# A change to a kernel

A Trainium2 kernel in raw Bass. Each change is traced through the code before it is run; then its result is given, and at the end why.

## The inputs

The reference program's inputs, by name, type and shape:

~~~text
L0_attn_x: float32 [8, 512, 128]
L0_attn_Wq: float32 [128, 128]
L0_attn_bq: float32 [128]
L0_attn_Wk: float32 [128, 128]
L0_attn_bk: float32 [128]
L0_attn_Wv: float32 [128, 128]
L0_attn_bv: float32 [128]
L0_attn_Wo: float32 [128, 128]
L0_attn_bo: float32 [128]
L0_attn_Wpk: float32 [128, 128]
L0_attn_bpk: float32 [128]
L0_attn_Wpq: float32 [128, 128]
L0_attn_bpq: float32 [128]
L0_attn_rel_emb: float32 [128, 128]
L0_ffn_W_r: float32 [128, 128]
L0_ffn_W_k: float32 [128, 128]
L0_ffn_W_v: float32 [128, 128]
L0_ffn_mu_r: float32 [128]
L0_ffn_mu_k: float32 [128]
L1_attn_Wq: float32 [128, 128]
L1_attn_Wk: float32 [128, 128]
L1_attn_Wv: float32 [128, 128]
L1_attn_u: float32 [16, 8]
L1_attn_v: float32 [16, 8]
L1_attn_Wo: float32 [128, 128]
L1_attn_bo: float32 [128]
L1_ffn_w1_w: float32 [512, 128]
L1_ffn_w1_s: float32 [512]
L1_ffn_w2_w: float32 [512, 128]
L1_ffn_w2_s: float32 [512]
L1_ffn_h1_w: float32 [512, 512]
L1_ffn_h1_s: float32 [512]
L1_ffn_h2_w: float32 [512, 512]
L1_ffn_h2_s: float32 [512]
L1_ffn_w3_w: float32 [128, 512]
L1_ffn_w3_s: float32 [128]
~~~

## The kernel

This version passes the check below. Parts that the changes do not touch are left out, as marked.

~~~python
from contextlib import ExitStack
import concourse.bass as bass
from concourse import mybir
F32 = mybir.dt.float32
BF16 = mybir.dt.bfloat16
U32 = mybir.dt.uint32
ALU = mybir.AluOpType
ACT = mybir.ActivationFunctionType
AX = mybir.AxisListType
B, T, C = 8, 512, 128
H = 16
DH = C // H
NT = T // 128
NHEAD = B * H
SPAN = 64
REL = 2 * SPAN
HID = 512
KH = HID // 128
EPS = 1e-5
Q_PART = [0, 0, 0, 1, 1, 2]
K_PART = [0, 1, 2, 0, 1, 0]
NTERM = len(Q_PART)
TERM_RUNS = [(0, 3, 0), (3, 2, 1), (5, 1, 2)]
# ... lines 24 to 27 left out
KHI, KLO, QLO, QHI = range(4)
GROUP = 4
NG = NHEAD // GROUP
# ... lines 31 to 37 left out
VC = DH + 1
VW = 32
BASE = 32
SCALE = {0: (3 * DH) ** -0.5, 1: DH ** -0.5}
def build(nc, t):
    top = ExitStack()
    with top:
        sems, held = {}, ExitStack()
        def sem(name):
            if name not in sems:
                sems[name] = held.enter_context(nc.semaphore(name))
            return sems[name]
        def start_phase():
            with nc.Block() as block:
                @block.sync
                def _(sp):
                    for handle in sems.values():
                        sp.sem_inc(handle, BASE)
        def end_phase():
            with nc.Block() as block:
                @block.sync
                def _(sp):
                    for handle in sems.values():
                        sp.sem_clear(handle)
            held.close()
            sems.clear()
        bank = [top.enter_context(nc.psum_tensor(f"bank{i}", [128, 512], F32)) for i in range(8)]
        def dram(name, shape, dt):
            return nc.dram_tensor(name, shape, dt, kind="Internal").ap()
        stack = {0: dram("stack0", [B, NTERM, C, 4, T], BF16), 1: dram("stack1", [B, NTERM, C, 4, T], BF16)}
        consts = dram("consts", [H, R0 - SR, 4, T], BF16)
        values = dram("values", [NG, 128, GROUP * NT * VC], F32)
# ... lines 70 to 75 stand in the diff
            with ExitStack() as ctx:
                def sb(name, shape, dt=F32):
                    return ctx.enter_context(nc.sbuf_tensor(name, shape, dt))
                wpk, wpq, relt = sb("wpk", [C, C]), sb("wpq", [C, C]), sb("relt", [C, REL])
                cols = sb("cols", [C, 4])
                sc = sb("sc", [C, 2])
                negblock = sb("negblock", [C, H])
                pk, pq = sb("pk", [C, REL]), sb("pq", [C, REL])
                d = sb("d", [C, 2, REL])
                e = sb("e", [C, REL + 1])
                e1 = sb("e1", [C, REL + 1])
                kc = sb("kc", [H, REL + T])
                parts = [sb(f"dp{i}", [C, 2, REL], BF16) for i in range(3)]
                kparts = [sb(f"kp{i}", [H, REL + T], BF16) for i in range(3)]
                rest, krest = sb("rest", [C, 2, REL]), sb("krest", [H, REL + T])
                ones, zeros = sb("ones", [SR, T], BF16), sb("zeros", [128, T], BF16)
                zf = sb("zf", [128, REL])
                bias = sb("bias", [C, 4])
                s_in, s_ps, s_pk, s_col, s_d = (sem(n) for n in ("tab_in", "tab_ps", "tab_pk", "tab_col", "tab_d"))
                s_e, s_kps, s_kc, s_part, s_out = (sem(n) for n in ("tab_e", "tab_kps", "tab_kc", "tab_part", "tab_out"))
                s_fill = sem("tab_fill")
                start_phase()
                with nc.Block() as block:
                    @block.sync
                    def _(sp):
                        for dst, src in ((wpk, t["WpkT"]), (wpq, t["WpqT"]), (relt, t["relT"]), (negblock, t["negblock"])):
                            sp.dma_start(dst[:, :], src).then_inc(s_in, 16)
                        for i, n in enumerate(("bq", "bk", "bpk", "bpq")):
                            sp.dma_start(cols[:, i:i + 1], t[n]).then_inc(s_in, 16)
                        sp.wait_ge(s_fill, BASE + 3)
                        zeros_of = lambda many, width: bass.AP(zf[:, :].tensor, 0, [[REL, 128], [0, many], [1, width]])
                        for at in (0, SPAN + T):
                            sp.dma_start(shear_a[:, :, at:at + SPAN].rearrange("s p c -> p s c"), zeros_of(4, SPAN)).then_inc(s_out, 16)
                        rows_b = shear_b.rearrange("s (n p) c -> p (s n) c", p=128)
                        for at in (0, 2 * REL):
                            sp.dma_start(rows_b[:, :, at:at + REL], zeros_of(4 * NT, REL)).then_inc(s_out, 16)
# ... lines 112 to 116 left out
                        for i in range(3):
                            sp.dma_start(table[:, SR + i, 0:REL], kparts[i][:, 0:REL]).then_inc(s_out, 16)
                            sp.dma_start(table[:, SR + i, REL:2 * REL], zeros[0:H, 0:REL]).then_inc(s_out, 16)
# ... lines 120 to 127 left out
                    def _(pe):
                        pe.wait_ge(s_in, BASE + 16 * 8)
                        pe.matmul(bank[0][:, 0:REL], wpk[:, :], relt[:, :], start=True, stop=True).then_inc(s_ps, 1)
                        pe.matmul(bank[1][:, 0:REL], wpq[:, :], relt[:, :], start=True, stop=True).then_inc(s_ps, 1)
                        pe.wait_ge(s_e, BASE + 4)
                        pe.matmul(bank[2][0:H, 0:REL + 1], negblock[:, :], e[:, :], start=True, stop=True).then_inc(s_kps, 1)
                    @block.scalar
                    def _(act):
                        act.wait_ge(s_in, BASE + 16 * 8)
                        nc.scalar.activation(sc[:, 0:1], cols[:, 0:1], ACT.Identity, scale=SCALE[0]).then_inc(s_col, 1)
                        nc.scalar.activation(sc[:, 1:2], cols[:, 3:4], ACT.Identity, scale=SCALE[0]).then_inc(s_col, 1)
                        act.wait_ge(s_ps, BASE + 2)
                        nc.scalar.activation(pk[:, :], bank[0][:, 0:REL], ACT.Identity, bias=cols[:, 2:3]).then_inc(s_pk, 1)
                        act.wait_ge(s_col, BASE + 2)
                        nc.scalar.activation(pq[:, :], bank[1][:, 0:REL], ACT.Identity, bias=sc[:, 1:2], scale=SCALE[0]).then_inc(s_pk, 1)
                    @block.vector
                    def _(v):
# ... lines 145 to 178 left out
                wq, wk, wv = sb("wq", [C, C]), sb("wk", [C, C]), sb("wv", [C, C])
# ... lines 180 to 243 left out
                    def _(act):
                        with act.Fori(0, B // 2) as i:
                            for p in range(2):
                                b = 2 * i + p
                                act.wait_ge(p_ps, BASE + 2 * b + 2)
                                act.wait_ge(p_rest, BASE + b - 1)
                                for arr, src, scale in ((QLO, 0, SCALE[0]), (QHI, 0, SCALE[0]), (KLO, 1, 1.0), (KHI, 1, 1.0)):
                                    last = nc.scalar.activation(full[p][:, arr, :], bank[3 * p + src][:, :], ACT.Identity,
                                                                bias=bias[:, arr:arr + 1], scale=scale)
                                last.then_inc(p_full, 1)
                                act.wait_ge(p_full, BASE + b + 1)
                                act.wait_ge(p_out[p], BASE + 16 * n_out * i)
                                nc.scalar.copy(part[p][:, 0, :, :], full[p][:, :, :]).then_inc(p_hi, 1)
# ... lines 257 to 278 left out
        def attention_phase(layer):
# ... lines 280 to 284 left out
            with ExitStack() as ctx:
                def sb(name, shape, dt=F32):
                    return ctx.enter_context(nc.sbuf_tensor(f"a{layer}_{name}", shape, dt))
                def s(name):
                    return sem(f"a{layer}_{name}")
# ... lines 290 to 296 left out
                ident = sb("ident", [128, 128])
# ... lines 298 to 408 left out
                with nc.Block() as block:
# ... lines 410 to 618 left out
                    def exp_tile(act, h, n):
# ... lines 620 to 622 left out
                        score, _ = tile_banks(h, n)
                        nc.scalar.activation(prob[h.slot % 2][:, n, :], score[:, :], ACT.Exp,
                                             bias=negmax[h.slot % 2][:, n:n + 1]).then_inc(exped, 1)
                    def copy_turned(act, h, k):
# ... lines 627 to 629 left out
                        nc.scalar.copy(probt[h.slot][:, k, :], turned_bank[k][:, :]).then_inc(copied, 1)
                    def group_out(act, h):
                        act.wait_ge(pv_mm, BASE + 16 * (h.use(GROUP) + 1))
                        act.wait_ge(out_written, BASE + 16 * h.use(GROUP))
                        nc.scalar.copy(outs[:, :], cbank[:, :]).then_inc(out_copied, 1)
                    def corr_out(act, h):
                        act.wait_ge(corr_mm, BASE + h.n + 1)
                        act.wait_ge(b_written, BASE + 16 * (h.n - 1))
                        nc.scalar.copy(corr[h.slot % 2][:, :, :], corr_bank[:, :].rearrange("p (n r) -> p n r", n=NT)).then_inc(corr_copied, 1)
                    @block.scalar
                    def _(act):
# ... lines 641 to 645 left out
                        def scalar_step(i, j, left, weighed=True):
                            own = Head(i, j)
                            for k in range(NT):
                                if left >= (k + EXP_AHEAD) // NT:
                                    exp_tile(act, *ahead(i, j, k, EXP_AHEAD))
                                copy_turned(act, own, k)
                                if k == 1 and weighed and j % GROUP == GROUP - 1:
                                    group_out(act, Head(i, j - j % GROUP - GROUP))
                            if rel and left >= CORR_AHEAD:
                                corr_out(act, Head(i, j + CORR_AHEAD))
                        for j in range(FIRST):
                            scalar_step(0, j, NHEAD, weighed=False)
                        with act.Fori(0, loops) as i:
                            for j in range(unroll):
                                scalar_step(i, FIRST + j, NHEAD)
# ... lines 661 to 666 stand in the diff
                def sb(name, shape, dt=F32):
                    return ctx.enter_context(nc.sbuf_tensor(f"d{layer}_{name}", shape, dt))
                def s(name):
                    return sem(f"d{layer}_{name}")
                loads = []
                N_FIRST = 3
                def const(name, shape, src, dt=F32):
                    tile = sb(name, shape, dt)
                    loads.append((tile, src))
                    return tile
                ident = const("ident", [128, 128], t["ident"])
                wo = const("wo", [C, C], t["WoT"] if first else t["Wo"])
                bo = const("bo", [128, C], (t["bo"] if first else t["bo1"]).partition_broadcast(128))
                if first:
                    w_r, w_k, w_v = (const(n, [C, C], t[n]) for n in ("W_rT", "W_kT", "W_vT"))
                    mu = const("mu", [C, 2], t["mu"])
                    wq, wqs, wk, wv = (const(n, [C, C], t[n]) for n in ("Wq", "Wq_swap", "Wk", "Wv"))
                    uv = const("uv", [C, 3], t["uv"])
                    trig = const("trig", [C, 4, T], t["trig"])
                    uvs = sb("uvs", [C, 3])
                    xt1 = sb("xt1", [C, 1 + T])
                    delta, xr, xk = sb("delta", [C, T]), sb("xr", [C, T]), sb("xk", [C, T])
                    kr, kact, gate = sb("kr", [C, T]), sb("kact", [C, T]), sb("gate", [128, NT, C])
                    x2 = sb("x2", [128, NT, C])
                    xt2 = sb("xt2", [C, T])
                    full = sb("full", [C, 4, T])
                    qv = sb("qv", [C, 2, T])
                    rot = sb("rot", [C, 4, T])
                    left = sb("left", [C, 4, T])
                    part = sb("part", [C, 3, 4 * T + 2], BF16)
                    vt = sb("vt", [128, H, NT, VC])
                else:
# ... lines 699 to 703 left out
                    xt1 = sb("xt1", [C, 1 + T])
                    silu, ha, hb, hc = (sb(n, [128, KH, T]) for n in ("silu", "ha", "hb", "hc"))
                    x2 = sb("x2", [128, NT, C])
                head_t, sums, head_n = sb("head_t", [C, T]), sb("sums", [C, T]), sb("head_n", [C, T])
                xin, xb, pre1, pre2, x1 = (sb(n, [128, NT, C]) for n in ("xin", "xb", "pre1", "pre2", "x1"))
                x1n = x1 if first else sb("x1n", [128, NT, C])
                stats, mv = sb("stats", [128, NT, 6]), sb("mv", [128, 2, NT, 2])
                veps, rstd, half = sb("veps", [128, NT]), sb("rstd", [128, 2, NT]), sb("half", [128, NT])
                drop = sb("drop", [128, NT, C])
                c_in, late_in, ready, held_off = s("c_in"), s("late_in"), s("ready"), s("held_off")
# ... lines 714 to 764 left out
                with nc.Block() as block:
# ... lines 766 to 786 left out
                        def write_stacks(b):
                            own = bass.ts(b, H)
                            hold(e["vt"], b + 1)
                            sp.dma_start(values[bass.ts(b, H // GROUP)].rearrange("g p c -> p g c"),
                                         vt[:, :, :, :].rearrange("p (g h) n c -> p g (h n c)", h=GROUP)).then_inc(e["vt_written"], 16)
                            hold(e["lo"], b + 1)
                            for first_term, n, q in TERM_RUNS:
                                dst = stack[1][b, first_term:first_term + n].rearrange("j c a t -> c j a t")
                                sp.dma_start(dst[:, :, 0, :], part[:, 0:n, 0:T]).then_inc(e["written"], 16)
                                for a, at in ((1, T), (2, 2 * T), (3, 3 * T + 1)):
                                    same = bass.AP(part[:, :, :].tensor, q * (4 * T + 2) + at, [[3 * (4 * T + 2), C], [0, n], [1, T]])
                                    sp.dma_start(dst[:, :, a, :], same).then_inc(e["written"], 16)
# ... lines 799 to 818 left out
                        def out_product(b):
                            pe.wait_ge(e["normed"], BASE + b + 1)
                            if first:
                                pe.wait_ge(e["sig"], BASE + b)
                            by_token(pe, out_bank, head_n, wo[:, :], e["out_mm"])
# ... lines 824 to 853 left out
                        def hidden(b, m, dst, w, src, ready, event):
                            for k in range(KH):
                                if m == 0:
                                    pe.wait_ge(ready, BASE + KH * b + k + 1)
                                last = pe.matmul(dst[:, :], w[:, k, 128 * m:128 * m + 128], src[:, k, :], start=(k == 0), stop=(k == KH - 1))
                            last.then_inc(event, 1)
# ... lines 860 to 966 left out
                    def _(v):
                        def normalise(b):
                            v.wait_ge(e["head_in"], BASE + 32 * b + 32)
                            v.reciprocal(sums[:, :], sums[:, :]).then_inc(e["recip"], 1)
                            v.wait_ge(e["recip"], BASE + b + 1)
                            v.tensor_tensor(head_n[:, :], head_t[:, :], sums[:, :], ALU.mult).then_inc(e["normed"], 1)
                            v.wait_ge(e["x_in"], BASE + 16 * b + 16)
                            for n in range(NT):
                                last = v.tensor_tensor(xb[:, n, :], xin[:, n, :], bo[:, :], ALU.add)
                            last.then_inc(e["biased"], 1)
                        def residual1(b):
                            v.wait_ge(e["biased"], BASE + b + 1)
                            v.wait_ge(e["out_mm"], BASE + b + 1)
                            v.tensor_tensor(pre1[:, :, :], out_bank[:, :].rearrange("p (n c) -> p n c", n=NT), xb[:, :, :],
                                            ALU.add).then_inc(e["summed"], 1)
                            v.wait_ge(e["summed"], BASE + b + 1)
                            statistics(v, b, pre1, 1)
# ... lines 984 to 993 left out
                            v.tensor_scalar(kr[:, :], ffn_k_bank[:, :], 0.0, None, ALU.max).then_inc(e["kr"], 1)
# ... lines 995 to 1009 left out
                        def rows2(b):
                            v.wait_ge(e["f_stored"], BASE + 16 * b)
                            rows(v, b, pre2, x2, 2)
# ... lines 1013 to 1017 left out
                        def step0(b, more, load):
# ... lines 1019 to 1021 left out
                            v.wait_ge(e["v_mm"], BASE + b + 1)
# ... lines 1023 to 1026 left out
                            last.then_inc(e["vt"], 1)
                            v.wait_ge(e["qk"], BASE + b + 1)
                            v.tensor_tensor(rot[:, 0, :], qv[:, 0, :], trig[:, 0, :], ALU.mult)
                            v.tensor_tensor(rot[:, 2, :], qv[:, 0, :], trig[:, 2, :], ALU.mult).then_inc(e["r2"], 1)
# ... lines 1031 to 1035 left out
                            v.tensor_tensor(full[:, 3, :], rot[:, 2, :], rot[:, 3, :], ALU.add).then_inc(e["rot"], 1)
# ... lines 1037 to 1041 left out
                            v.tensor_tensor(lf, flat, part[:, 0, 0:4 * T], ALU.subtract).then_inc(e["left"], 1)
                            if more:
                                relu(b + 1)
                            v.wait_ge(e["left"], BASE + b + 1)
                            v.tensor_copy(part[:, 1, 0:4 * T], lf).then_inc(e["mid"], 1)
                            v.wait_ge(e["mid"], BASE + b + 1)
                            v.tensor_tensor(part[:, 2, 0:4 * T], lf, part[:, 1, 0:4 * T], ALU.subtract).then_inc(e["lo"], 1)
# ... lines 1049 to 1051 left out
                        def step1(b, more, load):
                            for m in range(KH):
                                v.wait_ge(e["w2_mm"], BASE + KH * b + m + 1)
                                v.wait_ge(e["silu"], BASE + KH * b + m + 1)
                                v.scalar_tensor_tensor(out=ha[:, m, :], in0=bank[4 + m][:, :], scalar=fs[:, 1, m:m + 1],
                                                       in1=silu[:, m, :], op0=ALU.mult, op1=ALU.mult).then_inc(e["ha"], 1)
                            if more:
                                normalise(b + 1)
                                residual1(b + 1)
                                rows(v, b + 1, pre1, x1n, 1)
                            residual2(b)
                            if more:
                                keep_rows1(b + 1)
                            rows2(b)
                        if first:
                            v.memset(xt1[:, 0:1], 0.0).then_inc(fill, 1)
                            v.memset(vt[:, :, :, DH:VC], 1.0).then_inc(fill, 1)
                            for i in range(3):
                                v.memset(part[:, i, 4 * T:4 * T + 2], 0.0).then_inc(fill, 1)
                            v.wait_ge(fill, BASE + 5)
                        v.wait_ge(c_in, BASE + 16 * N_FIRST)
                        normalise(0)
                        residual1(0)
                        rows(v, 0, pre1, x1n, 1)
                        v.wait_ge(late_in, BASE + 16 * (len(loads) - N_FIRST))
                        keep_rows1(0)
                        if first:
                            token_mix(0)
                            relu(0)
                            residual2(0)
                            rows2(0)
                        steps(v, step0 if first else step1)
        tables_phase()
# ... lines 1085 to 1091 stand in the diff
        dense_phase(1)
def _tables(np):
    k = np.arange(T, dtype=np.float64)
    freq = (1.0 / np.float32(10000.0) ** (np.arange(0, DH, 2, dtype=np.float32) / np.float32(DH))).astype(np.float64)
    sin, cos = (lambda p: np.sin(p[None, :] * freq[:, None])), (lambda p: np.cos(p[None, :] * freq[:, None]))
    own = [np.concatenate([sin(p), sin(p)]) for p in (k, k + T)]
    swap = [np.concatenate([cos(p), -cos(p)]) for p in (k, k + T)]
    trig = np.stack([own[0], swap[0], own[1], swap[1]], 1)
    key = np.concatenate([cos(k), sin(k)]).astype(np.float32)
    bits = []
    left = key.copy()
    for _ in range(3):
        u = left.view(np.uint32)
        r = ((u + np.uint32(0x7FFF) + ((u >> 16) & 1)) >> 16).astype(np.uint32)
        bits.append(r.astype(np.uint16))
        left = left - (r << 16).astype(np.uint32).view(np.float32)
    p, c = np.arange(128)[:, None], np.arange(128)[None, :]
    block = -(np.arange(C)[:, None] // DH == np.arange(H)[None, :]).astype(np.float32)
    return {
        "ident": np.eye(128, dtype=np.float32), "mask0": (c >= p).astype(np.uint32), "mask1": (c >= p + 2).astype(np.uint32),
        "negblock": block, "trig": np.ascontiguousarray(np.tile(trig, (H, 1, 1)).astype(np.float32)),
        "poskey": np.concatenate([bits[i] for i in K_PART]),
    }
def kernel(**inputs):
# ... lines 1116 to 1120 left out
    swap = (np.arange(C) // DH) * DH + (np.arange(C) + DH // 2) % DH
# ... lines 1122 to 1154 left out
~~~

## The check

Each version is built for the chip and then run in the instruction-level simulator with its race detector on. The run must end, and the outputs must be finite and agree with the reference within bounds. A version can fail by a data race, a semaphore race, a deadlock, NaN or inf, wrong values, a read of memory that it has not written, or a refusal by the build. The simulator fills memory that was never written with NaN and refuses most reads of bytes that still belong to an earlier tile. The race detector takes semaphore waits and drains, with what follows from them, as order. Queue order serves between TensorE's matmuls and transposes, except in the row-tile case below; on another engine it does not order a compute instruction's write after an earlier compute instruction's read, whatever the distance. It also counts as data races, when nothing orders them, two engines on one PSUM bank and 32-partition quadrant, reads included; two matmuls from different row tiles of one tiling mode into one bank and quadrant; and two Pool instructions in which different Q7 cores both read or both write the same 16 partitions, the cores being counted from each operand's start partition. A wait on an engine's compute instruction covers its earlier compute instructions. Most reads of SBUF or PSUM bytes last written under another tensor's name are refused, padding included.

## Change 1, to the kernel above

~~~diff
--- before.py
+++ after.py
@@ -70,6 +70,7 @@
         table = dram("table", [H, R0, 2 * REL], BF16)
         heads_out = dram("heads_out", [NHEAD, VW, T], F32)
         resid = dram("resid", [B, T, C], F32)
+        inverse = dram("inverse", [NHEAD, T], F32)
         shear_a = dram("shear_a", [4, 128, PITCH_A], F32)
         shear_b = dram("shear_b", [4, T, PITCH_B], F32)
         def tables_phase():
@@ -661,6 +662,415 @@
                         for j in range(last):
                             scalar_step(loops, FIRST + j, last - 1 - j)
                         group_out(act, Head(loops, FIRST + last - GROUP))
+        def mixing_phase():
+            with ExitStack() as ctx:
+                def sb(name, shape, dt=F32):
+                    return ctx.enter_context(nc.sbuf_tensor(f"m_{name}", shape, dt))
+                def pair(name, shape, dt=F32):
+                    return [sb(f"{name}{i}", shape, dt) for i in range(2)]
+                def s(name):
+                    return sem(f"m_{name}")
+                ident, wo, bo = sb("ident", [128, 128]), sb("wo", [C, C]), sb("bo", [128, C])
+                w_r, w_k, w_v = (sb(n, [C, C]) for n in ("w_r", "w_k", "w_v"))
+                wq, wqs, wk, wv = (sb(n, [C, C]) for n in ("wq", "wqs", "wk", "wv"))
+                mu, uv, uvs = sb("mu", [C, 2]), sb("uv", [C, 3]), sb("uvs", [C, 3])
+                trig = sb("trig", [C, 4, T])
+                w_now, w_old = sb("w_now", [C, 2, C]), sb("w_old", [C, 2, C])
+                sums, inv = sb("sums", [128, B, T // 8]), sb("inv", [128, B, T // 8])
+                head_t, scale_t, xin = pair("head_t", [C, T]), pair("scale_t", [C, T]), pair("xin", [128, NT, C])
+                head_n, xb = sb("head_n", [C, T]), sb("xb", [128, NT, C])
+                pre1, pre2, drop = (sb(n, [128, NT, C]) for n in ("pre1", "pre2", "drop"))
+                x1, x2 = pair("x1", [128, NT, C]), pair("x2", [128, NT, C])
+                stats, mv = sb("stats", [128, 2, NT, 6]), sb("mv", [128, 2, NT, 2])
+                rstd, shift, half = sb("rstd", [128, 2, NT]), sb("shift", [128, 2, NT]), sb("half", [128, NT])
+                veps, minus = sb("veps", [128, 2, NT]), sb("minus", [128, 2, NT])
+                xt1, xt2 = sb("xt1", [C, 1 + T]), sb("xt2", [C, T])
+                kr, kact, gate = sb("kr", [C, T]), sb("kact", [C, T]), sb("gate", [128, NT, C])
+                qv, rot = sb("qv", [C, 2, T]), sb("rot", [C, 4, T])
+                full, part = pair("full", [C, 4 * T]), pair("part", [C, 3, 4 * T + 2], BF16)
+                left, vt = sb("left", [C, 4 * T]), pair("vt", [128, H, NT, VC])
+                HALF = 2 * T
+                first_in, mix_in, const_in, sum_in, inv_out = (s(n) for n in ("first_in", "mix_in", "const_in", "sum_in", "inv_out"))
+                inverted, uvs_set, blank, weighted, half_set = (s(n) for n in ("inverted", "uvs_set", "blank", "weighted", "half_set"))
+                head_in, scale_in, x_in = ([s(f"{n}{i}") for i in range(2)] for n in ("head_in", "scale_in", "x_in"))
+                normed, biased, out_mm, summed1, summed2 = (s(n) for n in ("normed", "biased", "out_mm", "summed1", "summed2"))
+                stat1, aggr1, veps1, rstd1, shift1, row1, flip1_mm, turn1 = (s(n) for n in ("stat1", "aggr1", "veps1", "rstd1", "shift1", "row1", "flip1_mm", "turn1"))
+                stat2, aggr2, veps2, rstd2, shift2, row2, flip2_mm, turn2 = (s(n) for n in ("stat2", "aggr2", "veps2", "rstd2", "shift2", "row2", "flip2_mm", "turn2"))
+                k_mm, r_mm, kv_mm, relu_done, squared, gate_set, gated = (
+                    s(n) for n in ("k_mm", "r_mm", "kv_mm", "relu_done", "squared", "gate_set", "gated"))
+                q_mm, qs_mm, key_mm, v_mm = (s(n) for n in ("q_mm", "qs_mm", "key_mm", "v_mm"))
+                q_out, qs_out, key_out, v_out = (s(n) for n in ("q_out", "qs_out", "key_out", "v_out"))
+                spun, rotated, hi_set, rest, mid_set, lo_set = (s(n) for n in ("spun", "rotated", "hi_set", "rest", "mid_set", "lo_set"))
+                stored, v_written, stack_written = ([s(f"{n}{i}") for i in range(2)] for n in ("stored", "v_written", "stack_written"))
+                N_STACK = 4 * len(TERM_RUNS)
+                q_bank, qs_bank, k_bank, v_bank, ffn_k_bank, flip2_bank, out_bank, flip1_bank = bank
+                gate_bank, kv_bank = out_bank, flip1_bank
+                def stages(i):
+                    return (b if 0 <= b < B else None for b in (i + 2, i + 1, i, i - 1))
+                STEPS = range(-2, B + 1)
+                start_phase()
+                with nc.Block() as block:
+                    @block.sync
+                    def _(sp):
+                        def load_sums(b0, b1):
+                            for b in range(b0, b1):
+                                one = bass.AP(heads_out.tensor, b * H * VW * T + DH * T, [[VW * T, H], [T // 8, 8], [1, T // 8]])
+                                sp.dma_start(sums[:, b, :], one).then_inc(sum_in, 16)
+                        def store_inverse(b0, b1):
+                            dst = bass.AP(inverse.tensor, b0 * H * T, [[T // 8, 128], [H * T, b1 - b0], [1, T // 8]])
+                            sp.dma_start(dst, inv[:, b0:b1, :]).then_inc(inv_out, 16)
+                        def load_head(b):
+                            sp.wait_ge(normed, BASE + b - 1)
+                            sp.dma_start(head_t[b % 2][:, :], heads_out[bass.ts(b, H), 0:DH, :]).then_inc(head_in[b % 2], 16)
+                        def load_scale(b):
+                            rep = bass.AP(inverse.tensor, b * H * T, [[T, H], [0, DH], [1, T]])
+                            sp.dma_start(scale_t[b % 2][:, :], rep).then_inc(scale_in[b % 2], 16)
+                        def load_x(b):
+                            sp.wait_ge(biased, BASE + b - 1)
+                            sp.dma_start(xin[b % 2][:, :, :], t["x"][b].rearrange("(n p) c -> p n c", p=128)).then_inc(x_in[b % 2], 16)
+                        def write_values(b):
+                            sp.wait_ge(v_out, BASE + b + 1)
+                            sp.dma_start(values[bass.ts(b, H // GROUP)].rearrange("g p c -> p g c"),
+                                         vt[b % 2][:, :, :, :].rearrange("p (g h) n c -> p g (h n c)", h=GROUP)).then_inc(v_written[b % 2], 16)
+                        def write_stacks(b):
+                            sp.wait_ge(lo_set, BASE + 2 * b + 2)
+                            for first_term, n, q in TERM_RUNS:
+                                dst = stack[1][b, first_term:first_term + n].rearrange("j c a t -> c j a t")
+                                sp.dma_start(dst[:, :, 0, :], part[b % 2][:, 0:n, 0:T]).then_inc(stack_written[b % 2], 16)
+                                for a, at in ((1, T), (2, 2 * T), (3, 3 * T + 1)):
+                                    same = bass.AP(part[b % 2][:, :, :].tensor, q * (4 * T + 2) + at, [[3 * (4 * T + 2), C], [0, n], [1, T]])
+                                    sp.dma_start(dst[:, :, a, :], same).then_inc(stack_written[b % 2], 16)
+                        def store_rows(b):
+                            sp.wait_ge(row2, BASE + b + 1)
+                            sp.dma_start(resid[b].rearrange("(n p) c -> p n c", p=128), x2[b % 2][:, :, :]).then_inc(stored[b % 2], 16)
+                        load_sums(0, 1)
+                        for dst, src in ((wo, t["WoT"]), (bo, t["bo"].partition_broadcast(128)), (ident, t["ident"])):
+                            sp.dma_start(dst[:, :], src).then_inc(first_in, 16)
+                        load_head(0)
+                        load_x(0)
+                        sp.wait_ge(inverted, BASE + 1)
+                        store_inverse(0, 1)
+                        load_sums(1, B)
+                        sp.wait_ge(inv_out, BASE + 16)
+                        load_scale(0)
+                        for dst, src in ((w_r, t["W_rT"]), (w_k, t["W_kT"]), (mu, t["mu"])):
+                            sp.dma_start(dst[:, :], src).then_inc(mix_in, 16)
+                        for dst, src in ((w_v, t["W_vT"]), (wq, t["Wq"]), (wqs, t["Wq_swap"]),
+                                         (wk, t["Wk"]), (wv, t["Wv"]), (uv, t["uv"])):
+                            sp.dma_start(dst[:, :], src).then_inc(const_in, 16)
+                        sp.dma_start(trig[:, :, :], t["trig"]).then_inc(const_in, 16)
+                        load_head(1)
+                        load_x(1)
+                        sp.wait_ge(inverted, BASE + 2)
+                        store_inverse(1, B)
+                        sp.wait_ge(inv_out, BASE + 32)
+                        load_scale(1)
+                        for i in STEPS:
+                            a, m, p, tail = stages(i)
+                            if a is not None and a + 2 < B:
+                                load_head(a + 2)
+                                load_scale(a + 2)
+                                load_x(a + 2)
+                            if p is not None:
+                                write_values(p)
+                            if tail is not None:
+                                write_stacks(tail)
+                            if m is not None:
+                                store_rows(m)
+                        for k in range(2):
+                            sp.wait_ge(stored[k], BASE + 16 * (B // 2))
+                            sp.wait_ge(v_written[k], BASE + 16 * (B // 2))
+                            sp.wait_ge(stack_written[k], BASE + 16 * N_STACK * (B // 2))
+                    @block.tensor
+                    def _(pe):
+                        cols = [slice(128 * n, 128 * n + 128) for n in range(NT)]
+                        def out_product(b):
+                            pe.wait_ge(normed, BASE + b + 1)
+                            pe.wait_ge(gate_set, BASE + b - 1)
+                            pe.wait_ge(summed1, BASE + b)
+                            for n in range(NT):
+                                last = pe.matmul(out_bank[:, cols[n]], head_n[:, cols[n]], wo[:, :], start=True, stop=True)
+                            last.then_inc(out_mm, 1)
+                        def flip_rows1(b):
+                            pe.wait_ge(row1, BASE + b + 1)
+                            pe.wait_ge(gated, BASE + b - 1)
+                            for n in range(NT):
+                                last = pe.transpose(flip1_bank[:, cols[n]], x1[b % 2][:, n, :], ident[:, :])
+                            last.then_inc(flip1_mm, 1)
+                        def flip_rows2(b):
+                            pe.wait_ge(row2, BASE + b + 1)
+                            for n in range(NT):
+                                last = pe.transpose(flip2_bank[:, cols[n]], x2[b % 2][:, n, :], ident[:, :])
+                            last.then_inc(flip2_mm, 1)
+                        def hidden_product(b):
+                            pe.wait_ge(turn1, BASE + b + 1)
+                            pe.wait_ge(relu_done, BASE + b)
+                            pe.matmul(ffn_k_bank[:, :], w_now[:, 1, :], xt1[:, 1:1 + T], start=True, stop=False)
+                            pe.matmul(ffn_k_bank[:, :], w_old[:, 1, :], xt1[:, 0:T], start=False, stop=True).then_inc(k_mm, 1)
+                        def gate_product(b):
+                            pe.wait_ge(summed1, BASE + b + 1)
+                            for n in range(NT):
+                                pe.matmul(gate_bank[:, cols[n]], xt1[:, 1 + 128 * n:129 + 128 * n], w_now[:, 0, :], start=True, stop=False)
+                                last = pe.matmul(gate_bank[:, cols[n]], xt1[:, cols[n]], w_old[:, 0, :], start=False, stop=True)
+                            last.then_inc(r_mm, 1)
+                        def value_product(b):
+                            pe.wait_ge(squared, BASE + b + 1)
+                            for n in range(NT):
+                                last = pe.matmul(kv_bank[:, cols[n]], kact[:, cols[n]], w_v[:, :], start=True, stop=True)
+                            last.then_inc(kv_mm, 1)
+                        def queries(b):
+                            pe.wait_ge(turn2, BASE + b + 1)
+                            pe.wait_ge(q_out, BASE + b)
+                            pe.matmul(q_bank[:, :], wq[:, :], xt2[:, :], start=True, stop=True).then_inc(q_mm, 1)
+                            pe.wait_ge(qs_out, BASE + b)
+                            pe.matmul(qs_bank[:, :], wqs[:, :], xt2[:, :], start=True, stop=True).then_inc(qs_mm, 1)
+                        def keys(b):
+                            pe.wait_ge(key_out, BASE + b)
+                            pe.matmul(k_bank[:, :], wk[:, :], xt2[:, :], start=True, stop=True).then_inc(key_mm, 1)
+                        def head_values(b):
+                            pe.wait_ge(v_out, BASE + b)
+                            for n in range(NT):
+                                last = pe.matmul(v_bank[:, cols[n]], xt2[:, cols[n]], wv[:, :], start=True, stop=True)
+                            last.then_inc(v_mm, 1)
+                        pe.wait_ge(first_in, BASE + 48)
+                        for i in STEPS:
+                            a, m, p, tail = stages(i)
+                            if m == 0:
+                                pe.wait_ge(const_in, BASE + 112)
+                                pe.wait_ge(weighted, BASE + 4)
+                            if m is not None:
+                                hidden_product(m)
+                            if p is not None:
+                                queries(p)
+                            if m is not None:
+                                gate_product(m)
+                            if p is not None:
+                                keys(p)
+                            if m is not None:
+                                value_product(m)
+                            if p is not None:
+                                head_values(p)
+                            if a is not None:
+                                out_product(a)
+                            if m is not None:
+                                flip_rows2(m)
+                            if a is not None:
+                                flip_rows1(a)
+                    @block.scalar
+                    def _(act):
+                        def hidden(b):
+                            act.wait_ge(k_mm, BASE + b + 1)
+                            nc.scalar.activation(kr[:, :], ffn_k_bank[:, :], ACT.Relu).then_inc(relu_done, 1)
+                            act.wait_ge(relu_done, BASE + b + 1)
+                            act.wait_ge(kv_mm, BASE + b)
+                            nc.scalar.activation(kact[:, :], kr[:, :], ACT.Square).then_inc(squared, 1)
+                        def open_gate(b):
+                            act.wait_ge(r_mm, BASE + b + 1)
+                            act.wait_ge(gated, BASE + b)
+                            nc.scalar.activation(gate[:, :, :], gate_bank[:, :].rearrange("p (n c) -> p n c", n=NT),
+                                                 ACT.Sigmoid).then_inc(gate_set, 1)
+                        def queries_out(b):
+                            act.wait_ge(q_mm, BASE + b + 1)
+                            act.wait_ge(rotated, BASE + 2 * b)
+                            act.wait_ge(rest, BASE + 2 * b - 2)
+                            nc.scalar.activation(qv[:, 0, :], q_bank[:, :], ACT.Identity, bias=uvs[:, 1:2], scale=SCALE[1])
+                            nc.scalar.activation(full[b % 2][:, T:2 * T], q_bank[:, :], ACT.Identity, bias=uvs[:, 0:1],
+                                                 scale=SCALE[1]).then_inc(q_out, 1)
+                            act.wait_ge(qs_mm, BASE + b + 1)
+                            nc.scalar.activation(qv[:, 1, :], qs_bank[:, :], ACT.Identity, bias=uvs[:, 2:3], scale=SCALE[1]).then_inc(qs_out, 1)
+                        def keys_out(b):
+                            act.wait_ge(key_mm, BASE + b + 1)
+                            nc.scalar.copy(full[b % 2][:, 0:T], k_bank[:, :]).then_inc(key_out, 1)
+                        def values_out(b):
+                            act.wait_ge(v_mm, BASE + b + 1)
+                            act.wait_ge(v_written[b % 2], BASE + 16 * (b // 2))
+                            nc.scalar.copy(vt[b % 2][:, :, :, 0:DH].rearrange("p h n d -> p n h d"),
+                                           v_bank[:, :].rearrange("p (n h d) -> p n h d", n=NT, d=DH)).then_inc(v_out, 1)
+                        def high(b):
+                            act.wait_ge(q_out, BASE + b + 1)
+                            act.wait_ge(key_out, BASE + b + 1)
+                            act.wait_ge(stack_written[b % 2], BASE + 16 * N_STACK * (b // 2))
+                            for h in range(2):
+                                act.wait_ge(rotated, BASE + 2 * b + 2 * h)
+                                own = slice(HALF * h, HALF * h + HALF)
+                                nc.scalar.copy(part[b % 2][:, 0, own], full[b % 2][:, own]).then_inc(hi_set, 1)
+                        def middle(b, h):
+                            act.wait_ge(rest, BASE + 2 * b + h + 1)
+                            own = slice(HALF * h, HALF * h + HALF)
+                            nc.scalar.copy(part[b % 2][:, 1, own], left[:, own]).then_inc(mid_set, 1)
+                        def rows1(b):
+                            act.wait_ge(shift1, BASE + b + 1)
+                            act.wait_ge(summed2, BASE + b - 1)
+                            act.wait_ge(flip1_mm, BASE + b - 1)
+                            for n in range(NT):
+                                last = nc.scalar.activation(x1[b % 2][:, n, :], pre1[:, n, :], ACT.Identity, bias=shift[:, 0, n:n + 1],
+                                                            scale=rstd[:, 0, n:n + 1])
+                            last.then_inc(row1, 1)
+                        def rows2(b):
+                            act.wait_ge(shift2, BASE + b + 1)
+                            act.wait_ge(stored[b % 2], BASE + 16 * (b // 2))
+                            act.wait_ge(flip2_mm, BASE + b - 1)
+                            for n in range(NT):
+                                last = nc.scalar.activation(x2[b % 2][:, n, :], pre2[:, n, :], ACT.Identity, bias=shift[:, 1, n:n + 1],
+                                                            scale=rstd[:, 1, n:n + 1])
+                            last.then_inc(row2, 1)
+                        def turned1(b):
+                            act.wait_ge(flip1_mm, BASE + b + 1)
+                            act.wait_ge(r_mm, BASE + b)
+                            nc.scalar.copy(xt1[:, 1:1 + T], flip1_bank[:, :]).then_inc(turn1, 1)
+                        def turned2(b):
+                            act.wait_ge(flip2_mm, BASE + b + 1)
+                            act.wait_ge(v_mm, BASE + b)
+                            nc.scalar.copy(xt2[:, :], flip2_bank[:, :]).then_inc(turn2, 1)
+                        for i in STEPS:
+                            a, m, p, tail = stages(i)
+                            if tail is not None:
+                                middle(tail, 0)
+                            if m is not None:
+                                hidden(m)
+                            if tail is not None:
+                                middle(tail, 1)
+                            if p == 0:
+                                act.wait_ge(const_in, BASE + 112)
+                                nc.scalar.activation(uvs[:, :], uv[:, :], ACT.Identity, scale=SCALE[1]).then_inc(uvs_set, 1)
+                                act.wait_ge(uvs_set, BASE + 1)
+                            if p is not None:
+                                queries_out(p)
+                            if m is not None:
+                                open_gate(m)
+                            if p is not None:
+                                keys_out(p)
+                                values_out(p)
+                            if m is not None:
+                                rows2(m)
+                            if a is not None:
+                                rows1(a)
+                            if m is not None:
+                                turned2(m)
+                            if a is not None:
+                                turned1(a)
+                            if p is not None:
+                                high(p)
+                    @block.gpsimd
+                    def _(p):
+                        def scales(k, b, aggr, veps_set, rs, sh, used):
+                            p.wait_ge(aggr, BASE + b + 1)
+                            p.wait_ge(used, BASE + b)
+                            p.tensor_scalar(veps[:, k, :], mv[:, k, :, 1], EPS, None, ALU.add).then_inc(veps_set, 1)
+                            p.tensor_scalar(minus[:, k, :], mv[:, k, :, 0], -1.0, None, ALU.mult).then_inc(veps_set, 1)
+                            p.wait_ge(veps_set, BASE + 2 * b + 2)
+                            p.tensor_tensor(rstd[:, k, :], veps[:, k, :], half[:, :], ALU.pow).then_inc(rs, 1)
+                            p.wait_ge(rs, BASE + b + 1)
+                            p.tensor_tensor(shift[:, k, :], minus[:, k, :], rstd[:, k, :], ALU.mult).then_inc(sh, 1)
+                        p.memset(half[:, :], -0.5).then_inc(half_set, 1)
+                        p.wait_ge(half_set, BASE + 1)
+                        for i in STEPS:
+                            a, m, own, tail = stages(i)
+                            if m is not None:
+                                scales(1, m, aggr2, veps2, rstd2, shift2, row2)
+                            if a is not None:
+                                scales(0, a, aggr1, veps1, rstd1, shift1, row1)
+                    @block.vector
+                    def _(v):
+                        def invert(b0, b1):
+                            v.wait_ge(sum_in, BASE + 16 * b1)
+                            v.reciprocal(inv[:, b0:b1, :], sums[:, b0:b1, :]).then_inc(inverted, 1)
+                        def normalise(b):
+                            v.wait_ge(x_in[b % 2], BASE + 16 * (b // 2) + 16)
+                            v.wait_ge(summed1, BASE + b)
+                            v.tensor_tensor(xb[:, :, :], xin[b % 2][:, :, :], bass.AP(bo[:, :].tensor, 0, [[C, 128], [0, NT], [1, C]]),
+                                            ALU.add).then_inc(biased, 1)
+                            v.wait_ge(head_in[b % 2], BASE + 16 * (b // 2) + 16)
+                            v.wait_ge(scale_in[b % 2], BASE + 16 * (b // 2) + 16)
+                            v.wait_ge(out_mm, BASE + b)
+                            v.tensor_tensor(head_n[:, :], head_t[b % 2][:, :], scale_t[b % 2][:, :], ALU.mult).then_inc(normed, 1)
+                        def residual1(b):
+                            v.wait_ge(biased, BASE + b + 1)
+                            v.wait_ge(out_mm, BASE + b + 1)
+                            v.wait_ge(row1, BASE + b)
+                            v.tensor_tensor(pre1[:, :, :], out_bank[:, :].rearrange("p (n c) -> p n c", n=NT), xb[:, :, :],
+                                            ALU.add).then_inc(summed1, 1)
+                        def moments(k, src, b, ready, stat, aggr, scaled):
+                            v.wait_ge(ready, BASE + b + 1)
+                            for n in range(NT):
+                                last = v.bn_stats(stats[:, k, n, :], src[:, n, :])
+                            last.then_inc(stat, 1)
+                            v.wait_ge(stat, BASE + b + 1)
+                            v.wait_ge(scaled, BASE + b)
+                            for n in range(NT):
+                                last = v.bn_aggr(mv[:, k, n, :], stats[:, k, n, :])
+                            last.then_inc(aggr, 1)
+                        def gated_sum(b):
+                            v.wait_ge(gate_set, BASE + b + 1)
+                            v.wait_ge(kv_mm, BASE + b + 1)
+                            v.tensor_tensor(drop[:, :, :], kv_bank[:, :].rearrange("p (n c) -> p n c", n=NT), gate[:, :, :],
+                                            ALU.mult).then_inc(gated, 1)
+                        def residual2(b):
+                            v.wait_ge(gated, BASE + b + 1)
+                            v.wait_ge(row2, BASE + b)
+                            v.wait_ge(row1, BASE + b + 1)
+                            v.tensor_tensor(pre2[:, :, :], drop[:, :, :], x1[b % 2][:, :, :], ALU.add).then_inc(summed2, 1)
+                        def spin(b):
+                            v.wait_ge(q_out, BASE + b + 1)
+                            v.tensor_tensor(rot[:, 0, :], qv[:, 0, :], trig[:, 0, :], ALU.mult)
+                            v.tensor_tensor(rot[:, 2, :], qv[:, 0, :], trig[:, 2, :], ALU.mult)
+                            v.wait_ge(qs_out, BASE + b + 1)
+                            v.tensor_tensor(rot[:, 1, :], qv[:, 1, :], trig[:, 1, :], ALU.mult)
+                            v.tensor_tensor(rot[:, 3, :], qv[:, 1, :], trig[:, 3, :], ALU.mult).then_inc(spun, 1)
+                        def rotate(b):
+                            v.wait_ge(spun, BASE + b + 1)
+                            v.tensor_tensor(full[b % 2][:, 2 * T:3 * T], rot[:, 0, :], rot[:, 1, :], ALU.add).then_inc(rotated, 1)
+                            v.tensor_tensor(full[b % 2][:, 3 * T:4 * T], rot[:, 2, :], rot[:, 3, :], ALU.add).then_inc(rotated, 1)
+                        def remainder(b, h):
+                            v.wait_ge(hi_set, BASE + 2 * b + h + 1)
+                            v.wait_ge(lo_set, BASE + 2 * b)
+                            own = slice(HALF * h, HALF * h + HALF)
+                            v.tensor_tensor(left[:, own], full[b % 2][:, own], part[b % 2][:, 0, own], ALU.subtract).then_inc(rest, 1)
+                        def low(b, h):
+                            v.wait_ge(mid_set, BASE + 2 * b + h + 1)
+                            own = slice(HALF * h, HALF * h + HALF)
+                            v.tensor_tensor(part[b % 2][:, 2, own], left[:, own], part[b % 2][:, 1, own], ALU.subtract).then_inc(lo_set, 1)
+                        v.memset(xt1[:, 0:1], 0.0).then_inc(blank, 1)
+                        for i in range(2):
+                            v.memset(vt[i][:, :, :, DH:VC], 1.0).then_inc(blank, 1)
+                            for j in range(3):
+                                v.memset(part[i][:, j, 4 * T:4 * T + 2], 0.0).then_inc(blank, 1)
+                        v.wait_ge(blank, BASE + 9)
+                        invert(0, 1)
+                        v.wait_ge(first_in, BASE + 48)
+                        normalise(0)
+                        invert(1, B)
+                        for i in STEPS:
+                            a, m, p, tail = stages(i)
+                            if a == 0:
+                                v.wait_ge(mix_in, BASE + 48)
+                                for k, w in enumerate((w_r, w_k)):
+                                    v.tensor_scalar(w_now[:, k, :], w[:, :], mu[:, k:k + 1], None, ALU.mult).then_inc(weighted, 1)
+                                for k, w in enumerate((w_r, w_k)):
+                                    v.wait_ge(weighted, BASE + 2)
+                                    v.tensor_tensor(w_old[:, k, :], w[:, :], w_now[:, k, :], ALU.subtract).then_inc(weighted, 1)
+                            if tail is not None:
+                                for h in range(2):
+                                    remainder(tail, h)
+                                for h in range(2):
+                                    low(tail, h)
+                            if p is not None:
+                                if p == 0:
+                                    v.wait_ge(const_in, BASE + 112)
+                                spin(p)
+                            if m is not None:
+                                gated_sum(m)
+                                residual2(m)
+                            if a is not None:
+                                residual1(a)
+                            if m is not None:
+                                moments(1, pre2, m, summed2, stat2, aggr2, shift2)
+                            if a is not None:
+                                moments(0, pre1, a, summed1, stat1, aggr1, shift1)
+                            if p is not None:
+                                rotate(p)
+                            if a is not None and a + 1 < B:
+                                normalise(a + 1)
         def dense_phase(layer):
             first = layer == 0
             with ExitStack() as ctx:
@@ -1085,7 +1495,7 @@
         end_phase()
         attention_phase(0)
         end_phase()
-        dense_phase(0)
+        mixing_phase()
         end_phase()
         attention_phase(1)
         end_phase()
~~~

### Trace

1. Hunks in order.
 - Hunk 1 adds the DRAM tensor `inverse` [128, 512] F32.
 - Hunk 2 adds `mixing_phase()`: about 127 KB per partition of `m_` tensors, 64 semaphores, and a pipeline with stages `a=i+2, m=i+1, p=i, tail=i-1` for i from -2 to 8. `gate_bank` is `out_bank` (bank 6). `kv_bank` is `flip1_bank` (bank 7).
 - Hunk 3 replaces `dense_phase(0)` with `mixing_phase()`.

2. Space and semaphores. The large items include the `part` pair at 24,600 B, the `full` pair at 16,384, `trig`, `rot` and `left` at 8,192 each, and the pairs `head_t`, `scale_t`, `xin`, `x1` and `x2` at 4,096 each. The total stays near 127 KB, far below about 208 KiB. The 64 semaphores are below the 256 on the core, of which some are reserved.

3. Is `inverse` laid out and ordered correctly? Partition h*8+j of `sums[:, b, :]` holds head h, columns 64j onward, from row DH=8 of `heads_out`. The store places partition p at offset 64p = h*512+64j, which is head h's row. `load_scale(0)` follows `sp.wait_ge(inv_out, BASE + 16)`. `load_scale(1)` and all later ones follow `BASE + 32`. The second store is issued only after the first wait passed, so neither threshold mixes increments.

4. Can `sum_in` be met by foreign increments? `invert(0,1)` waits for 16. The seven other loads are issued after `sp.wait_ge(inverted, BASE + 1)`, which follows that wait. `invert(1,B)` waits for all 128.

5. Reuse of input slots. `load_head(2)` waits for normed ≥ BASE+1, so `normalise(0)` has read `head_t[0]` and `scale_t[0]`; `load_scale(2)` follows it on SP. `load_x(2)` waits for biased ≥ BASE+1. For b=7, `load_head(7)` waits for BASE+6, given by `normalise(5)`, the last reader of slot 1.

6. Start-up, i=-2 (a=0). DVE does the 9 memsets, `invert(0,1)` and `normalise(0)`, giving normed 1. PE runs `out_product(0)`, where gate_set ≥ BASE-1 and summed1 ≥ BASE hold already. DVE then runs `residual1(0)` and `moments(0,...)`, and `scales` on Pool gives shift1. ACT runs `rows1(0)`, PE `flip_rows1(0)`, ACT `turned1(0)`. DVE ends with `normalise(1)`, waiting for summed1 ≥ BASE+1 and out_mm ≥ BASE+1, and gives normed 2. No cycle appears. The wait weighted ≥ BASE+4 on PE matches two `w_now` and two `w_old` increments.

7. i=-1 (a=1, m=0) on PE. The order is `hidden_product(0)`, `gate_product(0)`, `value_product(0)`, `out_product(1)`, `flip_rows2(0)`, `flip_rows1(1)`. `gate_product(0)` writes bank 6 after summed1 ≥ BASE+1, so `residual1(0)` has finished reading it. That handover is ordered.

8. Who reads bank 6 next? `open_gate(0)` on ACT waits for r_mm ≥ BASE+1, reads `gate_bank[:, :]`, and raises gate_set to BASE+1. `out_product(1)` then overwrites `out_bank`, the same bank on all four quadrants. Its wait is `pe.wait_ge(gate_set, BASE + b - 1)`, with b=1 that is BASE+0. This is true from the start, so it does not require `open_gate(0)` at all.

9. Does another wait close the gap? Candidates before `out_product(1)`:
 - normed ≥ BASE+2 comes from `normalise(1)` at the end of DVE's step -2, before any wait on gate_set.
 - summed1 ≥ BASE+1 comes from `residual1(0)`, also in step -2.
 - `value_product(0)` waits for squared ≥ BASE+1. That increment is on the Square activation in `hidden(0)`, which ACT issues before `open_gate(0)`. A wait covers earlier instructions, not the later one.
 - `queries`, `keys` and `head_values` are absent because p=-1.

 None follows the Sigmoid read. The read of bank 6 by ACT and the write by TensorE are unordered.

10. Is it only a first-trip matter? In a middle trip, i=2 has a=4, m=3, p=2. `out_product(4)` waits for gate_set ≥ BASE+3, which `open_gate(2)` supplies, while bank 6 holds the gate product of 3, whose reader gives BASE+4. `head_values(2)` waits for v_out ≥ BASE+2, from `values_out(1)` in the previous step. `keys(2)` waits for key_out ≥ BASE+2, likewise from the previous step. `queries(2)` waits on q_out and qs_out of trip 1 and on turn2 ≥ BASE+3, all issued before `open_gate(3)`. The gap repeats up to a=7 at i=5.

11. Does bank 7 have the same fault? `flip_rows1(1)` waits for gated ≥ BASE+0, also one short of `gated_sum(0)`. It also waits for row1 ≥ BASE+2. `rows1(1)` needs shift1, which needs aggr1 of `moments(0, pre1, 1, ...)`, which DVE issues after `gated_sum(0)` in that step, and `residual2(0)` waits gated ≥ BASE+1 in between. That chain closes bank 7. For bank 6 the same chain starts only after `out_product(1)`, since `residual1(1)` waits for out_mm, so it gives no help.

12. Remaining places, briefly. `turned1(1)` waits r_mm ≥ BASE+1, so both products have read `xt1`. `high(b)` waits for stack_written of b-2, and `values_out(b)` for v_written of b-2. `rows2(b)` waits on stored and flip2_mm. `remainder` waits for lo_set ≥ BASE+2b, so `left` is free. `high(p)` waits for rotated 2p+2, given by `rotate(p)`, which does not wait on `high(p)`. `part`'s pad columns and `vt`'s ones column are written by the memsets under blank. On Pool, `scales` touches only SBUF.

13. Weighing. The build and the start run through on the printed lines, with no cycle found. The first certain fault is the pair `open_gate(0)` reading bank 6 and `out_product(1)` writing it, unordered on every schedule. The Trainium skill's page "PSUM — Partial Sum Buffer" says the hardware does not arbitrate a TensorE write against a ScalarE read in one bank and quadrant but raises a collision error, so this counts as a race even where the timing happens to keep the values right. The forecast is a data race on PSUM bank 6.

Verdict before the run: it fails with a data race (chance of passing: 4 in 100).

### Result

The version failed with a data race.

~~~text
PsumBankConflict: PSUM bank conflict (core 0): Activation READ(bank6) and the earlier PE WRITE(bank6) both use PSUM bank 6, partitions 0-31, and nothing orders them: the earlier instruction is PE instruction #5197 and engine Activation is only synchronized with PE instructions through #5189.
Prior Instruction I-5249 :  PE Matmult out=[dt.float32@bank6_set+384:[[512, 128], [1, 128]]] in=[dt.float32@m_wo_set:[[128, 128], [1, 128]], dt.float32@m_head_n_set+384:[[512, 128], [1, 128]]] start_tensor_calc=True stop_tensor_calc=True tile_size=(128, 128) tile_position=(0, 0)  update:S[m_out_mm]++1
Current Instruction I-5615 : ACT Activation wait:S[m_gated]>=32 out=[dt.float32@m_gate_set:[[512, 128], [1, 512]]] in=[dt.float32@bank6_set:[[512, 128], [1, 512]], 0, 1, 0] func=ActivationFunctionType.Sigmoid  update:S[m_gate_set]++1
~~~

## Trying a fix

Steps 8 to 10 found it. I-5615 is `open_gate(0)`, whose wait m_gated>=32 is BASE + 0; I-5249, PE #5197, is the last matmul of `out_product(1)`. Activation is synchronized through #5189, eight earlier, the last matmul of `gate_product(0)`. The wait on `gate_set` needs BASE + b.

~~~diff
--- before.py
+++ after.py
@@ -787,5 +787,5 @@
                         def out_product(b):
                             pe.wait_ge(normed, BASE + b + 1)
-                            pe.wait_ge(gate_set, BASE + b - 1)
+                            pe.wait_ge(gate_set, BASE + b)
                             pe.wait_ge(summed1, BASE + b)
                             for n in range(NT):
~~~

`out_product(b)` now follows `open_gate(b - 1)`, the last reader of bank 6. That activation needs only products issued earlier on PE and results of earlier steps, so no cycle arises; for b = 0 the wait holds at once. The similar wait on `gated` in `flip_rows1` is already covered through `row1`, `shift1` and `aggr1`. Other reuse waits recount correctly, leaving values and unprinted lines as the risk. Chance of passing: 88 in 100.

The patched version passed the check.

The run confirms that `pe.wait_ge(gate_set, BASE + b)` removes the race and that no deadlock or second fault follows; a chip run was not made. The patch cures the fault. It gives up only the unsafe overlap of `out_product(b)` with the Sigmoid.

The forecast's "needs only products issued earlier on PE and results of earlier steps" is too narrow: `middle(tail, 1)`, ahead of the Sigmoid on ACT, waits for `rest` of the same step. That gives no cycle.

## Why change 1 failed

The deciding rule is in the check: a TensorE write and a ScalarE read of one bank and quadrant need order, whatever the schedule. `gate_bank` is `out_bank`, so each output product must follow the gate's reader.

Before the change, `out_product` had `pe.wait_ge(e["sig"], BASE + b)`, likely the same protection, since the lines that raise `sig` are left out.

The Trainium skill's page "PSUM — Partial Sum Buffer" says such an overlap raises `PSUM_COLLISION` and mostly spoils the read. Results on a chip can be wrong (not run). Even without overlap in time, an early `out_product(1)` replaces the gate product before the Sigmoid reads it.

The trace in hindsight. The forecast was right. Step 8 decided it by putting b=1 into the `gate_set` wait, and step 9 ruled out the other waits. The message confirms that pair. Recounted: 64 semaphores, about 127 KB, and a last overwrite at i=5 with a=7 and m=6. Step 11 stands on the code: `rows1(1)` needs `moments(0, pre1, 1, ...)`, issued on Vector after `gated_sum(0)`, so bank 7 was ordered although its `gated` wait was one short. The patched version leaves that wait as it was and passes, which agrees with step 11. Step 10's later trips were not reached by the message; the patched version passes with all of them run under the new wait.

To carry over. When two products share one PSUM bank under different names in an unrolled pipeline, put the first trip's numbers into each overwrite wait and check that it, or another wait ahead of the overwrite, demands the reader of the content just before it, not only the reader one use earlier.
